# A change to a kernel

A Trainium2 kernel in Tile. Each change is traced through the code before it is run; then its result is given, and at the end why.

## The inputs

From the reference program:

~~~python
kernel_name = 'mk_seq_preln_d2_jaxref_r8_b7c2e4'
~~~

The reference program's inputs, by name, type and shape:

~~~text
L0_attn_x: float32 [8, 1024, 128]
L0_attn_Wq: float32 [256, 128]
L0_attn_Wkv_down: float32 [64, 128]
L0_attn_Wk_up: float32 [256, 64]
L0_attn_Wv_up: float32 [256, 64]
L0_attn_Wo: float32 [128, 256]
L0_ffn_gate_w: float32 [14, 128]
L0_ffn_w1: float32 [14, 128, 256]
L0_ffn_b1: float32 [14, 256]
L0_ffn_w2: float32 [14, 256, 128]
L0_ffn_b2: float32 [14, 128]
L1_attn_Wq: float32 [128, 128]
L1_attn_Wk: float32 [128, 128]
L1_attn_Wv: float32 [128, 128]
L1_attn_Wo: float32 [128, 128]
L1_ffn_router_w: float32 [8, 128]
L1_ffn_W1: float32 [8, 128, 512]
L1_ffn_b1: float32 [8, 512]
L1_ffn_W2: float32 [8, 512, 128]
L1_ffn_b2: float32 [8, 128]
~~~

## The kernel

This version passes the check below. Parts that the changes do not touch are left out, as marked.

~~~python
from contextlib import ExitStack
from types import SimpleNamespace
import concourse.bass as bass
import concourse.tile as tile
from concourse import mybir
from concourse._compat import with_exitstack
F32 = mybir.dt.float32
BF16 = mybir.dt.bfloat16
U32 = mybir.dt.uint32
AF = mybir.ActivationFunctionType
ALU = mybir.AluOpType
AX = mybir.AxisListType
PSUM = bass.MemoryType.PSUM
P = 128
NB = 8
T = 1024
D = 128
CPB = T // P
NCHUNK = NB * CPB
# ... lines 20 to 25 left out
CAP0 = NB * T
TW0 = 256
TI0 = TW0 // P
NT0 = 2 * NB * T // TW0 + E0
# ... lines 30 to 37 left out
PAIR = 2
NPAIR = NCHUNK // PAIR
FEPS = 1e-6
E1, F1 = 8, 512
# ... lines 42 to 46 left out
CPK = BLK // P
NBLK = NB * T // BLK
NT1 = NB * T // TW0 + E1
ROWS1 = E1 * REG0 + TW0
# ... lines 51 to 66 left out
):
    nc = tc.nc
    keep = ctx.enter_context(tc.tile_pool(name="keep", bufs=1))
    stat = ctx.enter_context(tc.tile_pool(name="stat", bufs=2))
    xs = []
    for b in range(NB):
# ... lines 73 to 88 left out
    xT = [None] * NB
    mvs = [keep.tile([P, CPB, 2], F32, name=f"mv{b}", tag=f"mv{b}") for b in range(NB)]
    rstds = [keep.tile([P, CPB], F32, name=f"rs{b}", tag=f"rs{b}") for b in range(NB)]
    def probabilities(b, w_sb, ne, psum, ptag):
        lg = psum.tile([P, CPB, ne], F32, name="lg", tag=ptag)
# ... lines 94 to 97 left out
        shape = [P, CPB, ne]
        mx = stat.tile([P, CPB], F32, name="mx")
        nc.vector.tensor_reduce(mx, lg, AX.X, ALU.max)
        pr = stat.tile(shape, F32, name="pr", tag=f"pr{ne}")
        nc.vector.tensor_tensor(pr, lg, mx.unsqueeze(2).to_broadcast(shape), ALU.subtract)
        nc.scalar.activation(pr, pr, AF.Exp)
        sm = stat.tile([P, CPB], F32, name="sm")
        nc.vector.tensor_reduce(sm, pr, AX.X, ALU.add)
        nc.vector.reciprocal(sm, sm)
        nc.vector.tensor_tensor(pr, pr, sm.unsqueeze(2).to_broadcast(shape), ALU.mult)
        return pr
    def first_of_largest(pr, ne, indices, oh, fi):
        shape = [P, CPB, ne]
        pm = stat.tile([P, CPB], F32, name="pm")
        nc.vector.tensor_reduce(pm, pr, AX.X, ALU.max)
        cand = stat.tile(shape, F32, name="cand", tag=f"cand{ne}")
        nc.vector.tensor_tensor(cand, pr, pm.unsqueeze(2).to_broadcast(shape), ALU.is_equal)
        nc.vector.scalar_tensor_tensor(
            cand, cand, -NOT_AN_EXPERT, indices.unsqueeze(1).to_broadcast(shape), ALU.mult, ALU.add
        )
        nc.vector.tensor_reduce(fi, cand, AX.X, ALU.min)
        nc.vector.tensor_tensor(oh, cand, fi.unsqueeze(2).to_broadcast(shape), ALU.is_equal)
        return pm
    def expert_tables(tab, psum, ptag, counts, ne, nt):
        tot = psum.tile([P, ne], F32, name="tot", tag=ptag)
        nc.tensor.matmul(tot, lhsT=ones, rhs=counts, start=True, stop=True)
        per = CAP0 // TW0
        grid = tab.tile([P, ne, per], F32, name="grid")
        nc.vector.tensor_tensor(
            grid, tot.unsqueeze(2).to_broadcast([P, ne, per]),
            cst[:, C_TW:C_TW + per].unsqueeze(1).to_broadcast([P, ne, per]), ALU.is_gt,
        )
        tiles = tab.tile([P, ne], F32, name="tiles")
        nc.vector.tensor_reduce(tiles, grid, AX.X, ALU.add)
        upto = tab.tile([P, ne], F32, name="upto")
        nc.vector.tensor_tensor_scan(upto, ones[:, :ne], tiles, 0.0, ALU.mult, ALU.add)
        jshape = [1, nt, ne]
        past = tab.tile(jshape, F32, name="past")
        nc.vector.tensor_tensor(
# ... lines 137 to 147 stand in the diff
        nc.vector.memset(lead[:, ne:], float(ne * REG0))
# ... lines 149 to 161 stand in the diff
        def value(j):
            if j not in held:
                n = min(6, nt - j)
                _, values = nc.values_load_multi_w_load_instructions(
                    table[0:1, j:j + n], engines=[engine], min_val=0, max_val=top,
                    skip_runtime_bounds_check_because="the table is clamped where it is made",
                )
                held.update(zip(range(j, j + n), values))
            return held.pop(j)
        return value
    layer0 = ctx.enter_context(ExitStack())
    routes = layer0.enter_context(tc.tile_pool(name="routes", bufs=1))
    dram = ctx.enter_context(tc.tile_pool(name="dram", bufs=1, space=bass.MemoryType.DRAM))
    rows_in = dram.tile([ROWS0, D], F32, name="rows_in")
    rows_out = dram.tile([NT0 * TW0, D], F32, name="rows_out")
    chosen = routes.tile([P, 2, NB, CPB], F32, name="chosen")
    shares = routes.tile([P, 2, NB, CPB], F32, name="shares")
    ranks = routes.tile([P, 2, NB, CPB], F32, name="ranks")
    counts = routes.tile([P, E0], F32, name="counts")
    nc.gpsimd.memset(counts, 0.0)
    found = routes.tile([P, NB, 2, CPB], U32, name="found")
    layer0w = ctx.enter_context(ExitStack())
    blob = layer0w.enter_context(tc.tile_pool(name="blob", bufs=1)).tile([P, E0, B_END], F32, name="blob")
    with ExitStack() as ph:
        wts = ph.enter_context(tc.tile_pool(name="a_w", bufs=1))
        work = ph.enter_context(tc.tile_pool(name="a_work", bufs=2))
        stat0 = ph.enter_context(tc.tile_pool(name="a_stat", bufs=2))
        sc = ph.enter_context(tc.tile_pool(name="a_sc", bufs=3, space=PSUM))
        big = ph.enter_context(tc.tile_pool(name="a_big", bufs=3, space=PSUM))
        pvd = ph.enter_context(tc.tile_pool(name="a_pvd", bufs=1, space=PSUM))
        ph.enter_context(tc.manual_schedule(
            engines={mybir.EngineType.PE, mybir.EngineType.DVE, mybir.EngineType.Activation}
# ... lines 194 to 210 left out
        def load_rest():
            for b in range(1, NB):
# ... lines 213 to 216 left out
            pinned(
# ... lines 218 to 221 left out
                in_=nil.unsqueeze(1).to_broadcast([P, E0, TI0 * D]),
# ... lines 223 to 231 left out
        class Norm:
            def __init__(self, b, c0, n, xn, xt):
                self.b, self.c0, self.n, self.xn, self.xt = b, c0, n, xn, xt
                self.off = stat0.tile([P, n], F32, name=f"off{n}", bufs=3)
                self.st = stat0.tile([P, n, 6], F32, name=f"bnst{n}", bufs=2)
            def stats(self, i, n=2):
                for j in range(i, i + n):
                    nc.vector.bn_stats(self.st[:, j, :], xs[self.b][:, self.c0 + j, :])
                for j in range(i, i + n):
                    nc.vector.bn_aggr(mvs[self.b][:, self.c0 + j, :], self.st[:, j, :])
            def power(self):
                cs = slice(self.c0, self.c0 + self.n)
# ... lines 244 to 246 left out
            def offset(self):
                cs = slice(self.c0, self.c0 + self.n)
                nc.vector.scalar_tensor_tensor(
                    self.off, mvs[self.b][:, cs, 0], -1.0, rstds[self.b][:, cs], ALU.mult, ALU.mult
                )
            def scaled(self, i, shared=False):
                for j in (i, i + 1):
                    c = self.c0 + j
                    if shared and j % 2:
                        nc.vector.tensor_scalar(
                            self.xn[:, c, :], xs[self.b][:, c, :], mvs[self.b][:, c, 0:1],
                            rstds[self.b][:, c:c + 1], ALU.subtract, ALU.mult,
# ... lines 259 to 264 left out
            def turned(self, i, n=CPK):
                tp = bank((P, n, P), "tp")
                for j in range(n):
                    nc.tensor.transpose(tp[:, j, :], self.xn[:, self.c0 + i + j, :], ident)
                c = self.c0 + i
                nc.scalar.copy(self.xt[:, c * P:(c + n) * P], tp.rearrange("p c t -> p (c t)"))
# ... lines 271 to 297 left out
        def largest(n, qc, kb, hp, pools=(big, big)):
# ... lines 299 to 301 left out
            for h, pool in zip((2 * hp, 2 * hp + 1), pools):
# ... lines 303 to 308 left out
                nc.vector.tensor_reduce(nmps[n][:, h, qc, kb:kb + 1], ps, AX.X, ALU.max, negate=True)
        spreading = []
        def spread(n, qb):
            nm = stat0.tile([P, 4, CPK], F32, name="nm")
            spreading.append((n, qb, nm))
            nc.vector.tensor_reduce(nm, nmps[n][:, :, qb * CPK:(qb + 1) * CPK, :], AX.X, ALU.min)
# ... lines 315 to 343 left out
        def weigh(n, qb, kc, e, den, half=None):
# ... lines 345 to 349 left out
            for h in range(4):
                c0 = (4 * g + h) * HD0
                nc.tensor.matmul(
                    vds[key][32 * h:32 * h + 32, cols],
                    lhsT=ones[:, :HD0] if den else vs[b][:, kc, c0:c0 + HD0], rhs=e[:, h, cols],
                    start=kc == (1 if den else 0), stop=kc == CPB - 1 and half != 0,
                )
        def settle(n, qb, pieces):
# ... lines 358 to 363 left out
            w = BLK // pieces
            def divide(i):
                cols = slice(i * w, (i + 1) * w)
                nc.vector.reciprocal(s[:, cols], s[:, cols])
                pinned(
                    nc.gpsimd.tensor_tensor,
                    out_b[:, g, qb * BLK + i * w:qb * BLK + (i + 1) * w], top[:, cols], s[:, cols], ALU.mult,
                )
            return [lambda i=i: divide(i) for i in range(pieces)]
# ... lines 373 to 376 left out
        moving = []
# ... lines 378 to 380 left out
        class Finish:
            def __init__(self, b, c0, n):
                self.b, self.c0, self.n = b, c0, n
                self.shape = [P, n, E0]
                self.flat = "p c e -> p (c e)"
            def project(self, i, n=CPK):
                b, c0 = self.b, self.c0 + i
                ps = bank((P, n, D), "op")
                for j in range(n):
                    c = c0 + j
# ... lines 391 to 395 left out
                xv = xs[b][:, c0:c0 + n, :]
                nc.vector.tensor_tensor(xv, ps, xv, ALU.add)
            def norm(self):
# ... lines 399 to 403 left out
                return Norm(b, self.c0, self.n, self.xn, xT[b])
            def tile(self, name, shape=None, **kw):
                return stat0.tile([P, CPB, *(shape or self.shape)[2:]], F32, name=name, **kw)[:, :self.n]
            def logits(self):
                lg = bank(self.shape, "lg")
                for j in range(self.n):
                    c = self.c0 + j
                    nc.tensor.matmul(
                        lg[:, j, :], lhsT=xT[self.b][:, c * P:(c + 1) * P], rhs=gate_sb, start=True, stop=True
                    )
                mx = self.tile("mx", [P, self.n])
                nc.vector.tensor_reduce(mx, lg, AX.X, ALU.max)
                self.pr = self.tile("pr")
                nc.vector.tensor_tensor(
                    self.pr, lg, mx.unsqueeze(2).to_broadcast(self.shape), ALU.subtract
                )
            def exponentials(self):
                nc.scalar.activation(self.pr, self.pr, AF.Exp)
            def softmax(self):
                sm = self.tile("sm", [P, self.n])
                nc.vector.tensor_reduce(sm, self.pr, AX.X, ALU.add)
                nc.vector.reciprocal(sm, sm)
                nc.vector.tensor_tensor(
                    self.pr, self.pr, sm.unsqueeze(2).to_broadcast(self.shape), ALU.mult
                )
            def candidates(self, pr):
                pm = self.tile("pm", [P, self.n], bufs=4)
                nc.vector.tensor_reduce(pm, pr, AX.X, ALU.max)
                cand = self.tile("cand")
                nc.vector.tensor_tensor(cand, pr, pm.unsqueeze(2).to_broadcast(self.shape), ALU.is_equal)
                nc.vector.scalar_tensor_tensor(
                    cand, cand, -NOT_AN_EXPERT,
                    cst[:, C_I14:C_I14 + E0].unsqueeze(1).to_broadcast(self.shape), ALU.mult, ALU.add,
                )
                return pm, cand
            def choose(self, k, cand):
                fi = chosen[:, k, self.b, self.c0:self.c0 + self.n]
                nc.vector.tensor_reduce(fi, cand, AX.X, ALU.min)
                oh = self.tile(f"oh{k}_", bufs=2 - k)
                nc.vector.tensor_tensor(oh, cand, fi.unsqueeze(2).to_broadcast(self.shape), ALU.is_equal)
                return oh
            def first(self):
                self.p1, self.cand = self.candidates(self.pr)
            def second(self):
                self.oh1 = self.choose(0, self.cand)
                rest = self.tile("rest", bufs=1)
                nc.vector.scalar_tensor_tensor(rest, self.oh1, -2.0, self.pr, ALU.mult, ALU.add)
# ... lines 451 to 453 left out
            def fourth(self):
                self.oh2 = self.choose(1, self.cand)
            def weights(self):
# ... lines 457 to 460 left out
                for k, p in enumerate((self.p1, self.p2)):
                    nc.vector.tensor_tensor(shares[:, k, self.b, self.c0:self.c0 + self.n], p, s, ALU.mult)
            def count(self):
                n = self.n
                both, ahead = (
                    stat0.tile([P, E0, CPB + 1], F32, name=name, bufs=1) for name in ("both", "ahead")
                )
                if n < CPB:
                    nc.vector.memset(both, 0.0)
                nc.vector.tensor_copy(both[:, :, 0], counts)
                nc.vector.tensor_tensor(
                    both[:, :, 1:n + 1].rearrange("p e c -> p c e"), self.oh1, self.oh2, ALU.add
                )
                flat = "p e c -> p (e c)"
                nc.vector.tensor_tensor_scan(
                    ahead.rearrange(flat), restart.rearrange(flat), both.rearrange(flat), 0.0, ALU.mult, ALU.add
                )
                nc.vector.tensor_copy(counts, ahead[:, :, CPB])
                self.both, self.ahead = both[:, :, 1:n + 1], ahead[:, :, :n]
            def rank(self):
                ps = bank([P, E0, self.n], "rk")
                nc.tensor.matmul(
                    ps.rearrange("p e c -> p (e c)"), lhsT=below, rhs=self.both, start=True, stop=False
                )
                nc.tensor.matmul(
                    ps.rearrange("p e c -> p (e c)"), lhsT=ones, rhs=self.ahead, start=False, stop=True
                )
                self.picks = []
                for oh in (self.oh1, self.oh2):
                    pick = self.tile("cand")
                    nc.vector.tensor_tensor(pick, ps.rearrange("p e c -> p c e"), oh, ALU.mult)
                    self.picks.append(pick)
            def places(self):
                n, b, c0 = self.n, self.b, self.c0
                at = stat0.tile([P, 2, CPB], U32, name="at")
                for k in range(2):
                    mine = ranks[:, k, b, c0:c0 + n]
                    nc.vector.tensor_reduce(mine, self.picks[k], AX.X, ALU.add)
                    to = self.tile("to", [P, n])
                    nc.vector.scalar_tensor_tensor(
                        to, chosen[:, k, b, c0:c0 + n], float(REG0), mine, ALU.mult, ALU.add
                    )
                    nc.vector.tensor_scalar(at[:, k, :n], to, float(TW0), None, ALU.add)
                xn = self.xn
                def move(j, k):
                    ins = nc.gpsimd.indirect_dma_start(
                        out=rows_in, out_offset=bass.IndirectOffsetOnAxis(ap=at[:, k, j:j + 1], axis=0),
                        in_=xn[:, c0 + j, :], in_offset=None,
# ... lines 509 to 512 left out
                moving.extend(lambda j=j, k=k: move(j, k) for j in range(n) for k in range(2))
            def choice(self):
                return [
                    self.logits, self.exponentials, self.softmax, self.first, self.second, self.third,
                    self.fourth, self.count, self.rank, self.places, self.weights,
                ]
        blocks = [(n, qb) for n in range(2 * NB - 2) for qb in range(2)]
        blocks += [(2 * NB - 2, 0), (2 * NB - 1, 0), (2 * NB - 2, 1), (2 * NB - 1, 1)]
# ... lines 521 to 529 left out
        norms = [Norm(0, c0, CPK, xn, xT[0]) for c0 in (0, CPK)]
        for f in norms:
            f.stats(0, CPK)
            f.power()
        for f in norms:
            f.offset()
            for i in range(0, CPK, 2):
                f.scaled(i, shared=True)
            f.turned(0)
# ... lines 539 to 555 left out
        for h, piece in enumerate(beside):
            todo[h].append(piece)
        def at(h, f, *args):
            todo[h].append(lambda: f(*args))
        def normalised(h0, norm, stats, power, offset, scaled, turned):
# ... lines 561 to 611 left out
        for n, qb in blocks:
            for kc in range(CPB):
                for hp in range(2):
# ... lines 615 to 643 left out
                    if hp == 1:
                        weighing = (n, qb, kc, e)
                        if kc % 2 == 0:
                            first = e
# ... lines 648 to 681 left out
        for piece in f.choice():
            piece()
        for piece in moving:
# ... lines 685 to 696 left out
    counts1 = keep.tile([P, E1], F32, name="counts1")
# ... lines 698 to 729 left out
    with ExitStack() as ph:
        tab = ph.enter_context(tc.tile_pool(name="b_tab", bufs=1, reuse_waits="tile"))
        work = ph.enter_context(tc.tile_pool(name="b_work", bufs=2, reuse_waits="tile"))
        px = ph.enter_context(tc.tile_pool(name="b_px", bufs=2, space=PSUM, reuse_waits="tile"))
        ph_ps = ph.enter_context(tc.tile_pool(name="b_ph", bufs=4, space=PSUM, reuse_waits="tile"))
        py_ps = ph.enter_context(tc.tile_pool(name="b_py", bufs=2, space=PSUM, reuse_waits="tile"))
# ... lines 736 to 751 left out
            ps = px.tile([P, TI0, P], F32, name="px")
# ... lines 753 to 760 left out
                ps = ph_ps.tile([P, TW0], F32, name="ph")
# ... lines 762 to 767 left out
            ps = py_ps.tile([P, TI0, D], F32, name="py")
# ... lines 769 to 782 left out
        with tc.manual_schedule(
            engines={mybir.EngineType.PE, mybir.EngineType.DVE, mybir.EngineType.SP}
# ... lines 785 to 805 left out
        for b in range(NB):
            for k in range(2):
                pick = work.tile(shape, F32, name="pick")
                nc.vector.tensor_tensor(
                    pick, chosen[:, k, b, :].unsqueeze(2).to_broadcast(shape),
                    cst[:, C_J:C_J + E0].unsqueeze(1).to_broadcast(shape), ALU.is_equal,
                )
                nc.vector.tensor_tensor(pick, pick, tables0.base.unsqueeze(1).to_broadcast(shape), ALU.mult)
                to = work.tile([P, CPB], F32, name="to")
                nc.vector.tensor_reduce(to, pick, AX.X, ALU.add)
                nc.vector.tensor_tensor(found[:, b, k, :], ranks[:, k, b, :], to, ALU.subtract)
    layer0w.close()
    pv = keep.tile([P, E1, NCHUNK], F32, name="pv")
    late = ctx.enter_context(tc.tile_pool(name="late", bufs=1))
    blob_1 = late.tile([P, E1, L_END], F32, name="blob_1")
    where1 = late.tile([P, NCHUNK], U32, name="where1")
    with ExitStack() as ph:
        work = ph.enter_context(tc.tile_pool(name="c_work", bufs=2))
        pa = ph.enter_context(tc.tile_pool(name="c_pa", bufs=4, space=PSUM))
        stat1 = ph.enter_context(tc.tile_pool(name="c_stat", bufs=2))
        pk = ph.enter_context(tc.tile_pool(name="c_pk", bufs=1, space=PSUM))
        pm = ph.enter_context(tc.tile_pool(name="c_pm", bufs=3, space=PSUM))
        ph.enter_context(tc.manual_schedule(
            engines={mybir.EngineType.PE, mybir.EngineType.DVE, mybir.EngineType.Activation}
# ... lines 830 to 840 left out
        def stats(p):
            x1 = tokens_of(p)
            st = stat1.tile([P, PAIR, 6], F32, name="bnst1")
            mv = stat1.tile([P, PAIR, 2], F32, name="mv1", bufs=6)
            for i in range(PAIR):
                nc.vector.bn_stats(st[:, i, :], x1[:, i, :])
                nc.vector.bn_aggr(mv[:, i, :], st[:, i, :])
            ve = stat1.tile([P, PAIR], F32, name="ve1")
            nc.vector.tensor_scalar(ve, mv[:, :, 1], LN_EPS, None, ALU.add)
            rs = stat1.tile([P, PAIR], F32, name="rs1", bufs=6)
            tc.keep_in_program_order(nc.gpsimd.tensor_tensor(rs, ve, mhalf[:, :PAIR], ALU.pow))
            norms[p] = mv, rs
        def offset(p):
            mv, rs = norms[p]
            off = stat1.tile([P, PAIR], F32, name="off", bufs=4)
            nc.vector.scalar_tensor_tensor(off, mv[:, :, 0], -1.0, rs, ALU.mult, ALU.mult)
            norms[p] = off, rs
# ... lines 858 to 895 left out
        def combine(p, i):
            b, cs = at_pair(p)
            acc, c = accs[p], cs.start + i
            nc.vector.scalar_tensor_tensor(
                acc[:, i, :], gots[p][:, i, 1, :], shares[:, 1, b, c:c + 1], acc[:, i, :], ALU.mult, ALU.add
# ... lines 901 to 943 left out
        def advance(p, i, s):
# ... lines 945 to 955 left out
            nc.vector.tensor_tensor(state, sums[0], blockdiag, ALU.mult)
            n = 2 * i + s + 1
            states[p + n // 4, n % 4 // 2, n % 2] = state
        def scores1(p):
# ... lines 960 to 963 left out
            for g in range(2):
                nc.tensor.matmul(
                    ps[g].rearrange(flat), lhsT=low.rearrange("t s j -> t (s j)"),
                    rhs=later.unsqueeze(1).to_broadcast([SUB, PAIR * 4, SUB]), start=True, stop=True,
# ... lines 968 to 977 left out
            for g in range(4):
                if g >= 2:
                    nc.vector.tensor_tensor(
                        am[:, g].rearrange(flat), ps[g].rearrange(flat),
                        causal.unsqueeze(1).to_broadcast(shape), ALU.mult,
# ... lines 983 to 985 left out
        def within(p):
            oT = pm.tile([P, PAIR, 2, 2, SUB], F32, name="oT", tag="pm")
            am = ams.pop(p)
            for i in range(PAIR):
                for j in range(4):
                    hi, lo = divmod(j, 2)
                    for g in range(4):
                        last = nc.tensor.matmul(
                            oT[32 * g:32 * g + 32, i, hi, lo, :],
                            lhsT=vas[p % 4][:, H1 * i + 8 * lo + 4 * hi + g].rearrange("p s m -> p (s m)"),
                            rhs=am[:, g, i, j, :], start=True, stop=True,
                        )
            products[:] = [last.ins.name]
            oTs[p] = work.tile([P, PAIR, 2, 2 * SUB], F32, name="oTs")
            nc.scalar.copy(oTs[p], oT.rearrange("p c r l t -> p c r (l t)"))
        def turned(p):
# ... lines 1002 to 1017 left out
        def divide(p):
            o = os_.pop(p)
            z = work.tile([P, PAIR * H1], F32, name="z")
            nc.vector.tensor_scalar(z, o.rearrange("p c r g s m -> p (c r g s) m")[:, :, HD1], FEPS, None, ALU.add)
            nc.vector.reciprocal(z, z)
            atts[p] = att = work.tile([P, PAIR, 2, 8, HD1], F32, name="att")
            for i in range(PAIR):
                nc.vector.tensor_tensor(
                    att[:, i].rearrange("p s r m -> p r s m"),
                    o[:, i].rearrange("p r g s m -> p (r g) s m")[:, :, :, :HD1],
                    z[:, H1 * i:H1 * i + H1].rearrange("p (r s) -> p r s", s=2).unsqueeze(3).to_broadcast(
                        [P, 8, 2, HD1]
                    ),
                    ALU.mult,
                )
        def att_transposed(p):
            att = atts[p]
            tp = pm.tile([P, PAIR, P], F32, name="tp", tag="pm")
            for i in range(PAIR):
                nc.tensor.transpose(tp[:, i, :], att[:, i].rearrange("p s r m -> p (s r m)"), ident)
            atts[p] = work.tile([P, PAIR, 2, SUB], F32, name="attT")
            nc.scalar.copy(atts[p], tp.rearrange("p c (l t) -> p c l t", l=2))
        def project_out(p):
            attT = atts.pop(p)
            py = pm.tile([P, PAIR, D], F32, name="py", tag="pm")
            for i in range(PAIR):
                for lo in range(2):
                    for r, s in halves():
                        nc.tensor.matmul(
                            py[r, i, :], lhsT=attT[r, i, lo, :], rhs=wo_sb[r, lo, :],
                            start=lo == 0, stop=lo == 1,
                        )
            nc.vector.tensor_tensor(tokens_of(p), py, tokens_of(p), ALU.add)
        def back_norm(p):
            b, cs = at_pair(p)
            if p % PPB == 0:
                xT2s[b] = work.tile([P, T], F32, name="xT2", bufs=1)
            normalise(rows[b][:, cs, :D], p)
        def back_transposed(p):
            b, cs = at_pair(p)
            transposed(xT2s[b][:, cs.start * P:cs.stop * P], rows[b][:, cs, :D])
        moving = []
        class Route:
            def __init__(self, b, c0, n):
                self.b, self.c0, self.n = b, c0, n
                self.shape = [P, n, E1]
            def tile(self, name, shape=None):
                return stat1.tile([P, CPB, *(shape or self.shape)[2:]], F32, name=name, bufs=1)[:, :self.n]
            def logits(self):
                lg = pm.tile(self.shape, F32, name="lg", tag="pm")
                for j in range(self.n):
                    c = self.c0 + j
                    nc.tensor.matmul(
                        lg[:, j, :], lhsT=xT2s[self.b][:, c * P:(c + 1) * P], rhs=router_sb, start=True, stop=True
                    )
                mx = self.tile("mx1", [P, self.n])
                nc.vector.tensor_reduce(mx, lg, AX.X, ALU.max)
                self.pr = self.tile("pr1")
                nc.vector.tensor_tensor(
                    self.pr, lg, mx.unsqueeze(2).to_broadcast(self.shape), ALU.subtract
                )
            def exponentials(self):
                nc.scalar.activation(self.pr, self.pr, AF.Exp)
            def softmax(self):
                sm = self.tile("sm1", [P, self.n])
                nc.vector.tensor_reduce(sm, self.pr, AX.X, ALU.add)
                nc.vector.reciprocal(sm, sm)
                nc.vector.tensor_tensor(
                    self.pr, self.pr, sm.unsqueeze(2).to_broadcast(self.shape), ALU.mult
                )
            def first(self):
                self.top = self.tile("top", [P, self.n])
                nc.vector.tensor_reduce(self.top, self.pr, AX.X, ALU.max)
                self.cand = self.tile("cand1")
                nc.vector.tensor_tensor(
                    self.cand, self.pr, self.top.unsqueeze(2).to_broadcast(self.shape), ALU.is_equal
                )
                nc.vector.scalar_tensor_tensor(
                    self.cand, self.cand, -NOT_AN_EXPERT,
                    cst[:, C_I8:C_I8 + E1].unsqueeze(1).to_broadcast(self.shape), ALU.mult, ALU.add,
                )
            def choose(self):
                self.which = self.tile("which", [P, self.n])
                nc.vector.tensor_reduce(self.which, self.cand, AX.X, ALU.min)
                self.oh = self.tile("oh")
                nc.vector.tensor_tensor(
                    self.oh, self.cand, self.which.unsqueeze(2).to_broadcast(self.shape), ALU.is_equal
                )
            def count(self):
                n = self.n
                mine, ahead = (stat1.tile([P, E1, CPB + 1], F32, name=name, bufs=1) for name in ("mine", "ahead1"))
                if n < CPB:
                    nc.vector.memset(mine, 0.0)
                nc.vector.tensor_copy(mine[:, :, 0], counts1)
                nc.vector.tensor_copy(mine[:, :, 1:n + 1].rearrange("p e c -> p c e"), self.oh)
                flat = "p e c -> p (e c)"
                nc.vector.tensor_tensor_scan(
                    ahead.rearrange(flat), restart1.rearrange(flat), mine.rearrange(flat), 0.0, ALU.mult, ALU.add
                )
                nc.vector.tensor_copy(counts1, ahead[:, :, CPB])
                self.mine, self.ahead = mine[:, :, 1:n + 1], ahead[:, :, :n]
            def rank(self):
                ps = pm.tile([P, E1, self.n], F32, name="rk", tag="pm")
                flat = "p e c -> p (e c)"
                nc.tensor.matmul(ps.rearrange(flat), lhsT=below, rhs=self.mine, start=True, stop=False)
                nc.tensor.matmul(ps.rearrange(flat), lhsT=ones, rhs=self.ahead, start=False, stop=True)
                self.pick = self.tile("cand1")
                nc.vector.tensor_tensor(self.pick, ps.rearrange("p e c -> p c e"), self.oh, ALU.mult)
            def places(self):
                b, c0, n = self.b, self.c0, self.n
                to = self.tile("to1", [P, n])
                nc.vector.tensor_reduce(to, self.pick, AX.X, ALU.add)
                nc.vector.scalar_tensor_tensor(to, self.which, float(REG0), to, ALU.mult, ALU.add)
                cs = slice(b * CPB + c0, b * CPB + c0 + n)
                nc.vector.tensor_scalar(where1[:, cs], to, float(TW0), None, ALU.add)
                moving.extend(lambda c=c: move(rows[b], where1[:, b * CPB:(b + 1) * CPB], c) for c in range(c0, c0 + n))
            def keep_top(self):
                c0 = self.b * CPB + self.c0
                nc.vector.tensor_tensor(
                    pv[:, :, c0:c0 + self.n].rearrange("p e c -> p c e"), self.oh,
                    self.top.unsqueeze(2).to_broadcast(self.shape), ALU.mult,
                )
# ... lines 1140 to 1150 left out
            )
            tc.add_manual_dep(
                ins, last.name, mybir.DependencyInfo(mybir.DependencyClass.NoSync, mybir.DependencyReason.DATA),
                reason="the order of issue",
            )
        gathered = [0]
        def gather_to(n):
            for h in range(gathered[0], min(n, PAIR * NPAIR)):
                gather(*divmod(h, PAIR))
            gathered[0] = max(n, gathered[0])
        def stage(p, f, *args):
            if 0 <= p < NPAIR:
                f(p, *args)
        def scatter(n):
            for _ in range(n):
                if moving:
                    moving.pop(0)()
        def combined(p):
            weigh1(p)
            combine(p, 0)
            combine(p, 1)
            stats(p)
        slots = {}
        def planned(t, r, plan):
            pieces = (
                r.logits, r.exponentials, r.softmax, r.first, r.choose, r.count, r.rank, r.places, r.keep_top,
            )
            for f, (n, slot) in zip(pieces, plan):
                slots.setdefault((t + n, slot), []).append(f)
        for b in range(NB - 2):
            planned(PPB * b + PPB + 2, Route(b, 0, CPB), (
# ... lines 1182 to 1193 stand in the diff
        gather_to(4)
        combined(0)
        gather_to(6)
        offset(0)
        front_norm(0)
        front_transposed(0)
        combined(1)
        gather_to(8)
        front_project(0)
        combined(2)
        gather_to(9)
        offset(1)
        front_norm(1)
# ... lines 1207 to 1213 stand in the diff
            stage(t + 3, combine, 0)
            stage(t, scores1)
# ... lines 1216 to 1230 stand in the diff
            stage(t, advance, 0, 1)
            pieces(t, 1)
            stage(t - 1, turned)
            stage(t - 1, divide)
            stage(t + 3, offset)
# ... lines 1236 to 1241 stand in the diff
                for e in range(2 * t, 2 * t + 2):
                    store_nil(e)
            elif t < E1 // 2 + E1:
# ... lines 1245 to 1265 stand in the diff
                r = row_of1(j)
                t = work.tile([P, TI0, RW1], F32, name="xr", bufs=6)
                nc.sync.dma_start(
                    out=t.rearrange("p i d -> p (i d)"),
                    in_=rows1[bass.ds(r, TW0), :].rearrange("(p i) d -> p (i d)", i=TI0),
                )
                return t
            def stage1(j):
                e = expert_of1(j)
                t = work.tile([P, 1, L_END], F32, name="wt", bufs=3)
                nc.vector.tensor_copy(t, blob_1[:, bass.ds(e, 1), :])
                return t[:, 0, :]
            def turn1(t):
                ps = px.tile([P, TI0, P], F32, name="px")
                for i in range(TI0):
                    nc.tensor.transpose(ps[:, i, :], t[:, i, :D], ident)
                xt = work.tile([P, TW0], F32, name="xt", bufs=3)
                nc.vector.tensor_copy(xt, ps.rearrange("p i t -> p (i t)"))
                return xt
            def hidden1(w, xt):
                g = work.tile([P, K1, TW0], F32, name="g", bufs=3)
                for k in range(K1):
                    ps = ph_ps.tile([P, TW0], F32, name="ph")
                    nc.tensor.matmul(
                        ps, lhsT=w[:, L_W1 + k * P:L_W1 + (k + 1) * P], rhs=xt, start=True, stop=True
                    )
                    nc.scalar.activation(g[:, k, :], ps, AF.Relu, bias=w[:, L_B1 + k:L_B1 + k + 1])
                return g
            def output1(t, w, g):
                ps = py_ps.tile([P, TI0, D], F32, name="py")
                for i in range(TI0):
# ... lines 1297 to 1304 left out
                nc.vector.tensor_tensor(
                    y, ps, w[:, L_B2:L_B2 + D].unsqueeze(1).to_broadcast([P, TI0, D]), ALU.add
                )
                nc.vector.tensor_tensor(y, y, t[:, :, D:2 * D], ALU.add)
                for i in range(TI0):
                    ins = nc.gpsimd.indirect_dma_start(
                        out=out_rows, out_offset=bass.IndirectOffsetOnAxis(ap=at[:, i:i + 1], axis=0),
                        in_=y[:, i, :], in_offset=None, bounds_check=NB * T - 1, oob_is_err=False,
# ... lines 1313 to 1315 left out
            with tc.manual_schedule(
                engines={mybir.EngineType.PE, mybir.EngineType.DVE, mybir.EngineType.SP}
            ):
# ... lines 1319 to 1321 left out
                for j in range(NT1):
                    if j + 4 < NT1:
# ... lines 1324 to 1332 left out
        crowd = nc.values_load(
            over, min_val=0, max_val=NB * T,
# ... lines 1335 to 1342 left out
def dropped(ph, tc, nc, v):
    res = ph.enter_context(tc.tile_pool(name="e_res", bufs=1))
    work = ph.enter_context(tc.tile_pool(name="e_work", bufs=2))
    psum = ph.enter_context(tc.tile_pool(name="e_ps", bufs=2, space=PSUM))
    ones, pv = v.ones, v.pv
    full = [P, E1, NCHUNK]
    thr = res.tile([P, E1], F32, name="thr")
    nc.vector.memset(thr, 0.0)
    cmp = res.tile(full, F32, name="cmp")
    def wide(t):
        return t.unsqueeze(2).to_broadcast(full)
    def count(t):
        n = work.tile([P, E1], F32, name="n")
        nc.vector.tensor_reduce(n, t, AX.X, ALU.add)
        ps = psum.tile([P, E1], F32, name="pc", tag="pc")
        nc.tensor.matmul(ps, lhsT=ones, rhs=n, start=True, stop=True)
        return ps
    for i in range(STEPS1):
        bit = 0.5 ** i
        cand = work.tile([P, E1], F32, name="candidate")
        nc.vector.tensor_scalar(cand, thr, bit, None, ALU.add)
        nc.vector.tensor_tensor(cmp, pv, wide(cand), ALU.is_ge)
        up = work.tile([P, E1], F32, name="up")
        nc.vector.tensor_scalar(up, count(cmp), float(CAP1), bit, ALU.is_ge, ALU.mult)
        nc.vector.tensor_tensor(thr, thr, up, ALU.add)
    above = res.tile(full, F32, name="above")
    nc.vector.tensor_tensor(above, pv, wide(thr), ALU.is_gt)
    room = work.tile([P, E1], F32, name="room")
    nc.vector.tensor_scalar(room, count(above), -1.0, float(CAP1), ALU.mult, ALU.add)
    at = res.tile(full, F32, name="at")
    nc.vector.tensor_tensor(at, pv, wide(thr), ALU.is_equal)
    flat = "p e c -> p (e c)"
    before = psum.tile(full, F32, name="pc", tag="pc")
    nc.tensor.matmul(before.rearrange(flat), lhsT=v.below, rhs=at.rearrange(flat), start=True, stop=True)
    total = psum.tile(full, F32, name="pc", tag="pc")
    nc.tensor.matmul(total.rearrange(flat), lhsT=ones, rhs=at.rearrange(flat), start=True, stop=True)
    nc.vector.tensor_copy(cmp, v.scanmask.unsqueeze(1).to_broadcast(full))
    rank = res.tile(full, F32, name="rank")
    nc.vector.tensor_tensor_scan(
        rank.rearrange(flat), cmp.rearrange(flat), total.rearrange(flat), 0.0, ALU.mult, ALU.add
    )
    nc.vector.tensor_tensor(rank, rank, total, ALU.subtract)
    nc.vector.tensor_tensor(rank, before, rank, ALU.add)
    nc.vector.tensor_tensor(rank, rank, wide(room), ALU.is_lt)
    nc.vector.tensor_tensor(at, at, rank, ALU.mult)
    nc.vector.tensor_tensor(above, above, at, ALU.add)
    nc.vector.tensor_scalar(cmp, pv, 0.0, None, ALU.is_gt)
    nc.vector.tensor_tensor(above, above, cmp, ALU.mult)
    kept = res.tile([P, NCHUNK], F32, name="kept")
    nc.vector.tensor_reduce(kept, above.rearrange("p e c -> p c e"), AX.X, ALU.add)
    to = res.tile([P, NCHUNK], F32, name="to_d")
    nc.vector.scalar_tensor_tensor(to, kept, float(NB * T), v.tok, ALU.mult, ALU.add)
# ... lines 1395 to 1397 left out
    for blk in range(NBLK):
# ... lines 1399 to 1411 left out
        for k in range(K1):
            ps = psum.tile([P, BLK], F32, name="ph")
            nc.tensor.matmul(ps, lhsT=w[:, L_W1 + k * P:L_W1 + (k + 1) * P], rhs=xt, start=True, stop=True)
            nc.scalar.activation(g[:, k, :], ps, AF.Relu, bias=w[:, L_B1 + k:L_B1 + k + 1])
        py = psum.tile([P, CPK, D], F32, name="py")
# ... lines 1417 to 1423 left out
        nc.vector.tensor_tensor(
            y, py, w[:, L_B2:L_B2 + D].unsqueeze(1).to_broadcast([P, CPK, D]), ALU.add
        )
        nc.vector.tensor_tensor(y, y, row[:, :, D:2 * D], ALU.add)
        for i in range(CPK):
            c = blk * CPK + i
            nc.gpsimd.indirect_dma_start(
                out=v.out_rows, out_offset=bass.IndirectOffsetOnAxis(ap=rows[:, c:c + 1], axis=0),
                in_=y[:, i, :], in_offset=None, bounds_check=NB * T - 1, oob_is_err=False,
            )
def _constants(np):
# ... lines 1435 to 1446 left out
    c[:, C_I8:C_I8 + E1] = np.arange(E1) + NOT_AN_EXPERT
# ... lines 1448 to 1453 left out
def kernel(**inputs):
# ... lines 1455 to 1458 left out
    given = {
# ... lines 1460 to 1487 left out
        "blob1": np.concatenate(
            [
                a["L1_ffn_W1"].transpose(1, 0, 2),
                a["L1_ffn_W2"].reshape(E1, K1, P, D).transpose(2, 0, 1, 3).reshape(P, E1, K1 * D),
                a["L1_ffn_b1"].reshape(E1, K1, P).transpose(2, 0, 1),
                np.broadcast_to(a["L1_ffn_b2"], (P, E1, D)),
# ... lines 1494 to 1504 left out
    args.append(nc.dram_tensor("out_x", (NB, T, D), F32, kind="ExternalOutput").ap())
# ... lines 1506 to 1509 left out
~~~

## The check

Each version is built for the chip and then run in the instruction-level simulator with its race detector on. The run must end, and the outputs must be finite and agree with the reference within bounds. A version can fail by a data race, a semaphore race, a deadlock, NaN or inf, wrong values, a read of memory that it has not written, or a refusal by the build. The simulator fills memory that was never written with NaN and refuses most reads of bytes that still belong to an earlier tile. Tile gives a tile its slot at its first write; tiles of one tag take their slots in the order in which the code first writes them, while other ready work may be reordered; a deadlock over slots is found when the kernel is built. The race detector takes semaphore waits and drains, with what follows from them, as order. Queue order serves between TensorE's matmuls and transposes, except in the row-tile case below; on another engine it does not order a compute instruction's write after an earlier compute instruction's read, whatever the distance. It also counts as data races, when nothing orders them, two engines on one PSUM bank and 32-partition quadrant, reads included; two matmuls from different row tiles of one tiling mode into one bank and quadrant; and two Pool instructions in which different Q7 cores both read or both write the same 16 partitions, the cores being counted from each operand's start partition. A wait on an engine's compute instruction covers its earlier compute instructions. Most reads of SBUF or PSUM bytes last written under another tensor's name are refused, padding included.

## Change 1, to the kernel above

~~~diff
--- before.py
+++ after.py
@@ -137,11 +137,6 @@
             past, upto[0:1].unsqueeze(1).to_broadcast(jshape),
             cst[0:1, C_J:C_J + nt].unsqueeze(2).to_broadcast(jshape), ALU.is_le,
         )
-        ej = tab.tile([1, nt], F32, name="ej")
-        nc.vector.tensor_reduce(ej, past, AX.X, ALU.add)
-        nc.vector.tensor_scalar(ej, ej, float(ne - 1), None, ALU.min)
-        exp_j = tab.tile([1, nt], mybir.dt.int32, name="exp_j")
-        nc.vector.tensor_copy(exp_j, ej)
         base = tab.tile([P, ne], F32, name="base")
         nc.vector.scalar_tensor_tensor(base, upto, float(-TW0), tot, ALU.mult, ALU.add)
         lead = tab.tile([P, ne + 1], F32, name="lead")
@@ -149,13 +144,19 @@
         nc.vector.tensor_tensor(lead[:, :ne], base, cst[:, C_E0:C_E0 + ne], ALU.add)
         hop = tab.tile([P, ne], F32, name="hop")
         nc.vector.tensor_tensor(hop, lead[:, 1:], lead[:, :ne], ALU.subtract)
-        nc.vector.tensor_tensor(past, past, hop[0:1].unsqueeze(1).to_broadcast(jshape), ALU.mult)
+        hops = tab.tile(jshape, F32, name="hops")
+        nc.vector.tensor_tensor(hops, past, hop[0:1].unsqueeze(1).to_broadcast(jshape), ALU.mult)
         rj = tab.tile([1, nt], F32, name="rj")
-        nc.vector.tensor_reduce(rj, past, AX.X, ALU.add)
+        nc.vector.tensor_reduce(rj, hops, AX.X, ALU.add)
         nc.vector.scalar_tensor_tensor(rj, cst[0:1, C_J:C_J + nt], float(TW0), rj, ALU.mult, ALU.add)
         nc.vector.tensor_scalar(rj, rj, lead[0:1, 0:1], float(ne * REG0), ALU.add, ALU.min)
         row_j = tab.tile([1, nt], mybir.dt.int32, name="row_j")
         nc.vector.tensor_copy(row_j, rj)
+        ej = tab.tile([1, nt], F32, name="ej")
+        nc.vector.tensor_reduce(ej, past, AX.X, ALU.add)
+        nc.vector.tensor_scalar(ej, ej, float(ne - 1), None, ALU.min)
+        exp_j = tab.tile([1, nt], mybir.dt.int32, name="exp_j")
+        nc.vector.tensor_copy(exp_j, ej)
         return SimpleNamespace(exp_j=exp_j, row_j=row_j, base=base, tot=tot)
     def looked_up(table, nt, engine, top):
         held = {}
@@ -1182,12 +1183,8 @@
                 (0, 2), (1, 0), (1, 1), (1, 1), (2, 0), (2, 1), (3, 0), (3, 1), (3, 1),
             ))
         planned(NPAIR - 2, Route(NB - 2, 0, CPB), (
-            (0, 2), (1, 0), (1, 1), (1, 1), (1, 1), (1, 1), (2, 0), (2, 1), (2, 1),
+            (0, 2), (0, 2), (1, -1), (1, -1), (1, -1), (1, -1), (1, 0), (1, 1), (1, 2),
         ))
-        planned(NPAIR, Route(NB - 1, 0, CPB // 2), (
-            (0, 2), (1, 2), (1, 2), (1, 2), (2, 0), (2, 0), (2, 0), (2, 0), (2, 0),
-        ))
-        planned(NPAIR + 2, Route(NB - 1, CPB // 2, CPB // 2), ((0, 2),) * 9)
         def pieces(t, slot):
             for f in slots.pop((t, slot), ()):
                 f()
@@ -1207,7 +1204,7 @@
         front_transposed(1)
         offset(2)
         store_nil(E1)
-        for t in range(NPAIR + 3):
+        for t in range(NPAIR):
             stage(t + 3, weigh1)
             stage(t, keys_values)
             stage(t + 2, front_norm)
@@ -1216,15 +1213,17 @@
             stage(t - 1, advance, 1, 1)
             stage(t - 1, within)
             stage(t - 3, offset)
+            pieces(t, -1)
             gather_to(12 + 2 * t if t > 2 else (10, 13, 16)[t])
-            scatter(1)
+            scattered = 1 if 12 + 2 * t < PAIR * NPAIR else 2
+            scatter(scattered)
             stage(t + 2, front_transposed)
             stage(t - 2, att_transposed)
             stage(t + 3, combine, 1)
             stage(t, advance, 0, 0)
             stage(t + 3, stats)
             gather_to(13 + 2 * t if t > 2 else (11, 14, 17)[t])
-            scatter(1 if t < NPAIR else 8)
+            scatter(scattered)
             stage(t - 3, back_norm)
             pieces(t, 0)
             stage(t + 1, front_project)
@@ -1236,6 +1235,8 @@
             stage(t - 3, back_transposed)
             stage(t - 2, project_out)
             stage(t, advance, 1, 0)
+            if t == NPAIR - 1:
+                scatter(5)
             stage(t - 2, stats)
             pieces(t, 2)
             if t < E1 // 2:
@@ -1245,21 +1246,62 @@
                 e = t - E1 // 2
                 nc.scalar.dma_start(out=blob_1[:, e, :], in_=blob1[:, e, :])
         assert not slots
-        for piece in moving:
-            piece()
+        p = NPAIR - 1
+        within(p)
+        att_transposed(p - 1)
+        offset(p - 2)
+        back_norm(p - 2)
+        scatter(3)
+        turned(p)
+        divide(p)
+        project_out(p - 1)
+        back_transposed(p - 2)
+        stats(p - 1)
+        att_transposed(p)
+        project_out(p)
+        stats(p)
+        offset(p - 1)
+        back_norm(p - 1)
+        first, second = (Route(NB - 1, c0, CPB // 2) for c0 in (0, CPB // 2))
+        first.logits()
+        first.exponentials()
+        offset(p)
+        back_norm(p)
+        back_transposed(p - 1)
+        first.softmax()
+        first.first()
+        first.choose()
+        first.count()
+        back_transposed(p)
+        second.logits()
+        second.exponentials()
+        first.rank()
+        first.places()
+        scatter(4)
+        second.softmax()
+        second.first()
+        second.choose()
+        second.count()
+        second.rank()
+        second.places()
+        scatter(4)
+        assert not moving
+        first.keep_top()
+        second.keep_top()
     out_rows = out.rearrange("b t d -> (b t) d")
     with ExitStack() as ph:
-        tab = ph.enter_context(tc.tile_pool(name="d_tab", bufs=1))
+        tab = ph.enter_context(tc.tile_pool(name="d_tab", bufs=1, reuse_waits="tile"))
         over = tab.tile([1, 1], mybir.dt.int32, name="over")
         with ExitStack() as main:
-            work = main.enter_context(tc.tile_pool(name="d_work", bufs=2))
-            px = main.enter_context(tc.tile_pool(name="d_px", bufs=2, space=PSUM))
-            ph_ps = main.enter_context(tc.tile_pool(name="d_ph", bufs=4, space=PSUM))
-            py_ps = main.enter_context(tc.tile_pool(name="d_py", bufs=2, space=PSUM))
-            tables = expert_tables(tab, px, "px", counts1, E1, NT1)
-            most = tab.tile([1, 1], F32, name="most")
-            nc.vector.tensor_reduce(most, tables.tot[0:1, 1:], AX.X, ALU.max)
-            nc.vector.tensor_copy(over, most)
+            work = main.enter_context(tc.tile_pool(name="d_work", bufs=2, reuse_waits="tile"))
+            px = main.enter_context(tc.tile_pool(name="d_px", bufs=2, space=PSUM, reuse_waits="tile"))
+            ph_ps = main.enter_context(tc.tile_pool(name="d_ph", bufs=4, space=PSUM, reuse_waits="tile"))
+            py_ps = main.enter_context(tc.tile_pool(name="d_py", bufs=2, space=PSUM, reuse_waits="tile"))
+            with tc.manual_schedule(engines={mybir.EngineType.PE, mybir.EngineType.DVE}):
+                tables = expert_tables(tab, px, "px", counts1, E1, NT1)
+                most = tab.tile([1, 1], F32, name="most")
+                nc.vector.tensor_reduce(most, tables.tot[0:1, 1:], AX.X, ALU.max)
+                nc.vector.tensor_copy(over, most)
             row_of1 = looked_up(tables.row_j, NT1, mybir.EngineType.SP, E1 * REG0)
             expert_of1 = looked_up(tables.exp_j, NT1, mybir.EngineType.DVE, E1 - 1)
             def fetch1(j):
~~~

### Trace

1. The hunks in order.
   - `expert_tables`: the `ej`/`exp_j` block moves to the end. The product goes to a new tile `hops` instead of overwriting `past`.
   - Plans: `Route(NB - 2, ...)` gets new slots, slot -1 among them. The two half Routes of batch 7 leave the plan.
   - Loop: `range(NPAIR + 3)` becomes `range(NPAIR)`, with a new `pieces(t, -1)` and new `scatter` counts.
   - Tail: the last stages are written by hand from `p = NPAIR - 1`, and both half Routes are interleaved. These touch the `stat1` tags, PSUM tag `pm`, `where1` and `pv`.
   - Phase d: `reuse_waits="tile"` on the pools, and `expert_tables` runs under a manual schedule of PE and DVE.

2. `expert_tables`. `past` is written once by the `ALU.is_le` compare. `hops` is fully written by `tensor_tensor(hops, past, hop...)` before `tensor_reduce(rj, hops, ...)`. Is `past` still the 0/1 table when `ej` now reads it? The in-place multiply is gone, so the later reduce gives the same sum as before. Row 0 of one partition is used in every operand, and all are SBUF on VectorE. Growth for NT1 = 32 + 8 = 40 is 40·8·4 = 1280 bytes. For NT0 = 64 + E0, with E0 near 14 as `C_I14` suggests, it is near 4.4 KB. The SBUF total cannot be formed from the printed lines. Values agree.

3. Numbers for the loop. NCHUNK = 8·8 = 64, PAIR = 2, NPAIR = 32, and there are four pairs per batch, so the old loop ran t = 0..34 and the new one runs t = 0..31. Batch 5 is planned at 4·5+4+2 = 26 and ends at (29, 1). Batch 6 is planned at 30: logits and exponentials at (30, 2); softmax, first, choose, count at (31, -1); rank (31, 0); places (31, 1); keep_top (31, 2). All these slots are popped inside the loop, so `assert not slots` holds.

4. Does batch 6's logits have its input? At t = 30 `stage(t - 3, back_transposed)` handles pair 27, the last of batch 6, before `pieces(t, 2)`. `xT2` has `bufs=1`; batch 7's tile is first written by `back_transposed(28)` at t = 31, after the PE reads of batch 6 at t = 30. That order is the program order, so the slot frees in time.

5. Scatter counts. `places` of batch 3 appends 8 at (21, 1); trips 22 to 25 take 2 each, which is 8. Batch 4 appends at (25, 1); 12 + 2·26 = 64, so trips 26 and 27 take 4 each. Batch 5 appends at (29, 1); trips 30 and 31 take 4 each before slot 1. Batch 6 appends 8 at (31, 1); `scatter(5)` and the tail's `scatter(3)` take all 8. The halves add 4 and 4, taken by `scatter(4)` twice. `assert not moving` holds.

6. Does the tail run every stage of trips 32 to 34? Old trip 32 had advance(31,1,1), within 31, offset 29, att_transposed 30, back_norm 29, turned and divide 31, back_transposed 29, project_out 30, stats 30. The tail has all but `advance(31, 1, 1)`. Any state it stored would be `states[32, 0, 0]`, a pair that does not exist; its loss costs no reader. Trips 33 and 34 (offset, back_norm and back_transposed for 30 and 31, att_transposed, project_out and stats for 31) are present also. `first.logits()` needs chunks 0 to 3 of batch 7, pairs 28 and 29: pair 28 was turned at t = 31 and pair 29 in the tail before it. `second.logits()` follows `back_transposed(p)`. Inputs are in place.

7. Tiles of the two half Routes. `Route.tile` ends in `name=name, bufs=1`, with no tag beyond the name, so `first` and `second` share a single slot for each of `mx1`, `pr1`, `sm1`, `top`, `cand1`, `which`, `oh`, `to1`; `mine` and `ahead1` likewise. Question per tag: is every reader of `first`'s tile written before `second`'s first write?
   - `pr1`: last read of first's is in `first.first()`; second's write is in `second.logits()`, later. Closed.
   - `cand1`: first's `pick` is read last in `first.places()`, before `second.first()`. Closed.
   - `which`, `to1`: read last in `first.places()`, before `second.choose()`. Closed.
   - `mine`, `ahead1`: read last by PE in `first.rank()`, before `second.count()`. Closed.
   - `top`: written in `first.first()`; read in `keep_top` through `self.top.unsqueeze(2)`. `first.keep_top()` stands after `second.places()`. `second.first()` writes its own `top` before that. Not closed.
   - `oh`: written in `first.choose()`; read in `first.keep_top()`; `second.choose()` writes its own earlier. Not closed either.

8. Following `top`. The slot of first's `top` can go to second's only after all accessors of the former, `first.keep_top()` among them. Second's write is `nc.vector.tensor_reduce(self.top, self.pr, ...)`; the blocking reader is `nc.vector.tensor_tensor(pv[...], self.oh, self.top..., ALU.mult)`. Both are on VectorE. The phase is under `tc.manual_schedule` with `mybir.EngineType.DVE` in its engines, and the tail is inside it, since the stack `ph` closes only after. Could the scheduler hoist `keep_top` above `second.first()`? On a manually scheduled engine the written order stands, so it cannot. The write needs a slot that only a later instruction of the same queue can free.

9. Did the earlier version meet this? Its first half Route had keep_top at (34, 2), and the second's nine pieces were appended to the same slot's list afterwards, so `first.keep_top` preceded `second.first`. There one slot was enough. Batch 6 to `first` in the new version also keeps order: keep_top at (31, 2) comes before the tail. Only the two halves overlap.

10. Remaining places. PSUM tag `pm` has three buffers, and each Route reads its `lg` or `rk` in the piece that fills it, so none is held across pieces. `mv1` and `rs1` have six buffers and `off` four; the tail's live pairs 29 to 31 fit. In phase d, `over` is written under the manual schedule and read later through `values_load`. The effect of `reuse_waits` on the allocator is not printed in full.

11. Weighing. Values, asserts and inputs close. The single-buffer `top` (and then `oh`) forms a cycle that does not depend on timing: second's write waits for `first.keep_top()`, which is queued behind it on VectorE. A slot deadlock is found when the kernel is built, before any data moves. The forecast is a deadlock at build.

Verdict before the run: it deadlocks (chance of passing: 4 in 100).

### Result

The version deadlocked.

~~~text
DeadlockException: Deadlock detected!
Tile top_22887 (needed by I-22888, InstTensorReduce from kernel.py::1091) is waiting for a slot of tag 'top' (without tag= or offset=, a tile's tag is its name) of pool 'c_stat' (bufs=1); all of that tag's slots are held by top_22832.
If the tiles on a line above must be live at the same time, raise bufs= for their tag or give some of them another tag.
  line 1548, in kernel: with tile.TileContext(nc) as tc:
~~~

## Trying a fix

Steps 7 and 8 found this. The message's `top_22887` is the second half Route's `top`, wanted by `I-22888`, the `tensor_reduce` in `first`; `top_22832` is the first half's, in the only slot of tag `top` in `c_stat`. `oh` has the same fault, so `first.keep_top()` must precede `second.first()`.

~~~diff
--- before.py
+++ after.py
@@ -1280,4 +1280,5 @@
         scatter(4)
         second.softmax()
+        first.keep_top()
         second.first()
         second.choose()
@@ -1287,5 +1288,4 @@
         scatter(4)
         assert not moving
-        first.keep_top()
         second.keep_top()
     out_rows = out.rearrange("b t d -> (b t) d")
~~~

The last reads of the first half's `top` and `oh` now stand before the second half's writes on VectorE, so both single slots can free. No buffer or space is added, and the two halves write disjoint columns of `pv`. The deadlock may have hidden another fault: the phase d pools under `reuse_waits`. The remaining tail order traced clean, so passing is likely. Chance of passing: 84 in 100.

The patched version passed the check.

The run confirms that this order builds and gives correct values under the check; the patched version was not run on a chip. The patch cures the fault for the check. It adds no buffer and gives up only the placing of `first.keep_top()` behind the second half's pieces, so that one VectorE instruction stands earlier. The `oh` half of the cause was not tested alone.

## Why change 1 failed

`Route.tile` gives every tag a single buffer, and a slot passes on only after its last reader. Under `manual_schedule` with `mybir.EngineType.DVE`, that reader must stand before the next write of the tag on VectorE. Before the change the plan ensured this: all of the first half's pieces ran before the second half's nine.

On a chip. The build stops while the instructions are being ordered, so no program exists and nothing reaches a chip.

The trace in hindsight. Steps 7 and 8 decided it: the tag-by-tag walk left `top` and `oh` open, and step 8 closed the cycle on VectorE.

Step 9 is false in "Its first half Route had keep_top at (34, 2)" and in "appended to the same slot's list". The ninth entry of that plan is (2, 0) from NPAIR = 32, so `keep_top` ran at (34, 0). Second's nine pieces were alone in (34, 2). The order it concludes still holds.

Step 6's remark that the lost `advance(31, 1, 1)` "costs no reader" rested partly on left-out lines. The patched version also omits that call and passes, which settles the doubt for the check. The conflict over `oh` was never reported by a run; the patched version does not have it.

To carry over. When two objects that share single-buffered tags are interleaved by hand on a manually scheduled engine, check for each tag that the last read of the first object's tile is written before the second object's first write. A deferred final piece such as `keep_top` is the one to look at.
